# A change to a kernel

A Trainium2 kernel in raw Bass. Each change is traced through the code before it is run; then its result is given, and at the end why.

## The inputs

From the reference program:

~~~python
kernel_name = 'mk_gnn_preln_d1_gnn_r8_98e71b'
_drawn_inputs = setup_inputs
def setup_inputs(seed: int=0):
    np.random.seed(seed)
    _w = jnp.asarray
    def _rec_inputs():
        import jax
        import jax.numpy as jnp
        _gk = jax.random.key(seed)
        x = -0.0005121 + 1.001 * jax.random.normal(jax.random.fold_in(_gk, 1), (12500, 64), jnp.float32)
        _s = jax.random.randint(jax.random.fold_in(_gk, 2), (100000,), 0, 12500, jnp.int32)
        _d = jax.random.randint(jax.random.fold_in(_gk, 3), (100000,), 0, 12500, jnp.int32)
        _loop = jnp.arange(12500, dtype=jnp.int32)
        src = jnp.concatenate([_s, _d, _loop])
        dst = jnp.concatenate([_d, _s, _loop])
        _o = jnp.argsort(dst, stable=True)
        src = src[_o]
        dst = dst[_o]
        edge_weight1 = jax.random.uniform(jax.random.fold_in(_gk, 12), (212500, 1), jnp.float32, 0.0, 0.999999)
        return (x, src, dst, edge_weight1)
    x, src, dst, edge_weight1 = _rec_inputs()
    def _L0_gnn_setup():
        import jax, jax.numpy as jnp
        import numpy as np
        N_NODES = 6250
        N_EDGES = 100000
        NODE_NF = 64
        HIDDEN_NF = 128
        def _linear_params(key, fan_in, fan_out):
            kw, kb = jax.random.split(key)
            bound = 1.0 / np.sqrt(fan_in)
            W = jax.random.uniform(kw, (fan_in, fan_out), minval=-bound, maxval=bound, dtype=jnp.float32)
            b = jax.random.uniform(kb, (fan_out,), minval=-bound, maxval=bound, dtype=jnp.float32)
            return (W, b)
        key = jax.random.key(seed)
        ks = jax.random.split(key, 8)
        h = jax.random.normal(ks[0], (N_NODES, NODE_NF), dtype=jnp.float32)
        row = jax.random.randint(ks[1], (N_EDGES,), 0, N_NODES)
        col = jax.random.randint(ks[2], (N_EDGES,), 0, N_NODES)
        dist = jax.random.uniform(ks[3], (N_EDGES, 1), dtype=jnp.float32)
        eW1, eb1 = _linear_params(ks[4], 2 * NODE_NF + 1, HIDDEN_NF)
        eW2, eb2 = _linear_params(ks[5], HIDDEN_NF, HIDDEN_NF)
        nW1, nb1 = _linear_params(ks[6], HIDDEN_NF + NODE_NF, HIDDEN_NF)
        nW2, nb2 = _linear_params(ks[7], HIDDEN_NF, NODE_NF)
        return {'h': h, 'row': row, 'col': col, 'dist': dist, 'eW1': eW1, 'eb1': eb1, 'eW2': eW2, 'eb2': eb2, 'nW1': nW1, 'nb1': nb1, 'nW2': nW2, 'nb2': nb2}
    _L0_gnn_all = _L0_gnn_setup()
    _L0_gnn_in = {k: v for k, v in _L0_gnn_all.items() if k in ('eW1', 'eb1', 'eW2', 'eb2', 'nW1', 'nb1', 'nW2', 'nb2')}
    del _L0_gnn_all
    return {'x': x, 'src': src, 'dst': dst, 'edge_weight1': edge_weight1, 'L0_gnn_eW1': _L0_gnn_in['eW1'], 'L0_gnn_eb1': _L0_gnn_in['eb1'], 'L0_gnn_eW2': _L0_gnn_in['eW2'], 'L0_gnn_eb2': _L0_gnn_in['eb2'], 'L0_gnn_nW1': _L0_gnn_in['nW1'], 'L0_gnn_nb1': _L0_gnn_in['nb1'], 'L0_gnn_nW2': _L0_gnn_in['nW2'], 'L0_gnn_nb2': _L0_gnn_in['nb2']}
def setup_inputs(seed=0):
    import zlib
    import numpy as np
    out = dict(_drawn_inputs(seed))
    spreads = {}
    factors = {'edge_weight1': 43.543, 'L0_gnn_eb1': 2.706, 'L0_gnn_nb1': 4.602}
    for name, (base, spread) in spreads.items():
        noise = np.random.default_rng([zlib.crc32(name.encode()), seed]).standard_normal(out[name].shape)
        drawn = base * np.exp(spread * noise) if base else spread * noise
        out[name] = jnp.asarray(drawn.astype(out[name].dtype))
    for name, factor in factors.items():
        out[name] = (out[name] * factor).astype(out[name].dtype)
    return out
~~~

## The kernel

This version passes the check below. Parts that the changes do not touch are left out, as marked.

~~~python
import concourse.bass as bass
from concourse import mybir
from contextlib import ExitStack
N, NF, HF = 12500, 64, 128
E = 212500
P = 128
NB = (N + P - 1) // P
NPAD = NB * P
LAST = N - (NB - 1) * P
NBIN = NB + 1
C = 1664
LASTC = E - (P - 1) * C
# ... lines 13 to 29 stand in the diff
def gnn(nc, x, src, dst, ew, eW1, eb1, eW2, eb2, nW1, nb1, nW2, nb2, out):
    fp32, bf16, i32 = mybir.dt.float32, mybir.dt.bfloat16, mybir.dt.int32
    ALU, ACT, AX = mybir.AluOpType, mybir.ActivationFunctionType, mybir.AxisListType
    ds = bass.ds
    rec_d = nc.dram_tensor("rec_d", (TRASH + NS * CH, R * 4), i32).ap()
    rows_d = rec_d[0:TRASH, :].rearrange("c (r w) -> (c r) w", w=4)
    q_d = nc.dram_tensor("q_d", (NPAD, HF), fp32).ap()
    hT_d = nc.dram_tensor("hT_d", (NF, NPAD), fp32).ap()
    with ExitStack() as ctx:
        def sb(name, shape, dt):
            return ctx.enter_context(nc.sbuf_tensor(name, shape, dt))
        def sem(name):
            return ctx.enter_context(nc.semaphore(name))
        iof = sb("iof", [P, P], fp32)
        iob = sb("iob", [P, P], bf16)
        pidx = sb("pidx", [P, 1], fp32)
        identf = sb("identf", [P, P], fp32)
# ... lines 47 to 53 stand in the diff
        W1ab = sb("W1ab", [NF, 2, HF], fp32)
        c_bc = sb("c_bc", [P, HF], fp32)
        b2_bc = sb("b2_bc", [P, HF], fp32)
        b2s = sb("b2s", [P, 3, HF], bf16)
        b2r = sb("b2r", [P, HF], fp32)
        msk = sb("msk", [P, 3], fp32)
        B2 = sb("B2", [P, U, HF], bf16)
# ... lines 61 to 67 left out
        P3all = sb("P3", [P, 3 * NPAD], bf16)
        P3 = [P3all[:, q * NPAD:(q + 1) * NPAD] for q in range(3)]
        XA = P3all[:, 0:2 * NB * NF].bitcast(fp32).rearrange("p (b f) -> p b f", f=NF)
        HA = P3all[0:NF, 2 * NB * NF:2 * NB * NF + 2 * NPAD].bitcast(fp32)
        BIG = sb("BIG", [P, NPAD], fp32)
        AGG = BIG
        def part(a, n):
            return BIG[:, a:a + n]
        VAL = part(0, 2 * C).rearrange("p (c w) -> p c w", w=2)
        SRC = part(2 * C, C).bitcast(i32)
        DST = part(3 * C, C).bitcast(i32)
        AO = [part(2 * C + k * GC * P, GC * P).rearrange("p (c a) -> p c a", a=P) for k in range(4)]
        o1 = 2 * C + 4 * GC * P
        BV = [part(o1 + k * 16 * CW, 16 * CW).rearrange("p (c v b) -> p c v b", v=2, b=CW) for k in range(2)]
        assert o1 + 32 * CW <= 4 * C
        o1 = 4 * C
# ... lines 84 to 98 stand in the diff
        o1 = 4 * C
        OA = [P3all[:, o1 + j * CG * 8:o1 + (j + 1) * CG * 8].rearrange("p (c h) -> p c h", h=8) for j in range(2)]
        o1 += 2 * CG * 8
        OB = [P3all[:, o1 + j * CG * 16:o1 + (j + 1) * CG * 16].rearrange("p (c l) -> p c l", l=16) for j in range(2)]
        o1 += 2 * CG * 16
        M1 = P3all[0:32, o1:o1 + 512].bitcast(fp32).rearrange("p (s j l) -> p s j l", j=4, l=16)
        MK = P3all[0:32, o1 + 512:o1 + 640].bitcast(fp32).rearrange("p (j l) -> p j l", l=16)
        RR = P3all[0:32, o1 + 640:o1 + 768].bitcast(fp32).rearrange("p (s l) -> p s l", l=16)
        HMK = P3all[0:32, o1 + 768:o1 + 1024].bitcast(fp32).rearrange("p (h l) -> p h l", l=16)
        HM = [P3all[0:32, o1 + 1024 * j:o1 + 1024 * (j + 1)].bitcast(fp32) for j in (1, 2)]
        BT = sb("BT", [1, NT], i32)
        BK = sb("BK", [P, C], bf16)
        GA = sb("GA", [P, 4 * U * HF], fp32)
        used = [0]
        def ga(shape, dt):
            o, used[0] = used[0], used[0] + shape[1]
# ... lines 115 to 122 stand in the diff
        nI = ga([P, NS], i32)
        ccT = ga([P, NS], fp32)
        lbT = ga([P, NS], fp32)
        lbR = ga([P, NS], fp32)
        gA = [ga([P, NS], fp32) for j in range(2)]
        dl = ga([P, NS], fp32)
        dd = ga([P, NS], fp32)
        dd3 = sb("dd3", [P, NS, 3], bf16)
        dsum = sb("dsum", [P, CHB], fp32)
        SI = ga([P, NS], fp32)
        lbn = ga([P, NS], fp32)
        IDX = [ga([P, CHB], i32) for k in range(4)]
        cl = ga([P, 8], fp32)
        cli = ga([P, 1], i32)
        POS = [ga([P, 2 * SC], fp32) for k in range(2)]
        AF = [ga([P, 2 * SC], fp32) for k in range(2)]
        AFn = [ga([P, 2 * SC], fp32) for k in range(2)]
        BF = [ga([P, 2 * SC], fp32) for k in range(2)]
        PI = ga([P, 2 * SC], i32)
        i1 = ga([P, 2 * SC], i32)
        i2 = ga([P, 2 * SC], i32)
        i3 = ga([P, 2 * SC], i32)
        pki = ga([P, CW], i32)
        shi = ga([P, CW], i32)
        CB = 7
        NCH = NB // CB
        XC = [sb(f"XC{j}", [P, CB, NF], fp32) for j in range(2)]
        XM = sb("XM", [P, CB, NF], fp32)
        SQ = sb("SQ", [P, CB, NF], fp32)
        H = [sb(f"H{j}", [P, CB, NF], fp32) for j in range(2)]
        st = sb("st", [P, 4, CB], fp32)
        HT = [sb(f"HT{j}", [NF, CB * P], fp32) for j in range(2)]
        QS = [sb(f"QS{j}", [P, CB, HF], fp32) for j in range(2)]
# ... lines 156 to 163 stand in the diff
        E2 = [ED[:, (6 + k) * 512:(7 + k) * 512] for k in range(2)]
        F1 = E1 + E2
        IOJ = ED[:, 0:CH]
        IR = (NT + 15) // 16
# ... lines 168 to 177 stand in the diff
        s_x = [sem(f"s_x{j}") for j in range(2)]
        s_hq = [sem(f"s_hq{j}") for j in range(2)]
        s_rec = [sem(f"s_rec{k}") for k in range(4)]
        s_g = [sem(f"s_g{k}") for k in range(4 * U)]
        QB = 12
        NQ = (NB + QB - 1) // QB
        s_fx = [sem(f"s_fx{k}") for k in range(NQ)]
        s_v = sem("s_v")
        NW = 12
        def blocks(g, engine):
            return nc.values_load_multi_w_load_instructions(
                BT[0:1, ds(g * U, U)], engines=[engine], min_val=0, max_val=(NB - 1) * P,
                skip_runtime_bounds_check_because="BT is clipped to them when it is made")[1]
# ... lines 191 to 202 stand in the diff
                t0 = 14 + 28 * q
                for name, off, f in parts:
                    if off is None:
                        for b in range(CB):
                            at.setdefault(t0 + 10 + 3 * b + name, []).append((f, q, b))
                    else:
                        at.setdefault(t0 + off, []).append((f, q, None))
            return at
        nchunk = [min(4, NB - 4 * q) for q in range((NB + 3) // 4)]
        full = (P - 1) * C
# ... lines 213 to 228 left out
        def _(e):
            e.wait_ge(s["ms"], 3)
            for t, a in ((SRC, src), (DST, dst)):
                for r0, r1 in ((0, 112), (112, P - 1)):
                    e.dma_start(t[r0:r1, :], a[r0 * C:r1 * C].rearrange("(p c) -> p c", c=C)).then_inc(s["ed"], 16)
                e.dma_start(t[P - 1:P, 0:LASTC], a[full:E].rearrange("(p c) -> p c", c=LASTC)).then_inc(s["ed"], 16)
# ... lines 235 to 252 left out
            for q in range(NCH):
                ge(e, s["xm"], q - 1)
                if q == NCH - 1:
                    e.wait_ge(s["ms"], 4)
# ... lines 257 to 260 left out
            for k in range(4):
                e.wait_ge(s[f"scat{k}"], 16 * CHB * (NS // 4))
# ... lines 263 to 276 left out
            e.wait_ge(s["z1"], NG)
# ... lines 278 to 287 left out
        def _(e):
            e.memset(SRC, NB * P).then_inc(s["ms"], 1)
            e.memset(DST, 0).then_inc(s["ms"], 1)
            e.memset(TWv, 0.0).then_inc(s["ms"], 1)
            e.iota(iof[:, :], pattern=[[1, P]], base=0, channel_multiplier=0,
                   allow_small_or_imprecise_dtypes=True).then_inc(s["io"], 1)
            e.iota(pidx[:, :], pattern=[[0, 1]], base=0, channel_multiplier=1,
                   allow_small_or_imprecise_dtypes=True).then_inc(s["io"], 1)
            e.memset(ones[:, :], 1.0).then_inc(s["io"], 1)
            e.memset(onesf[:, :], 1.0).then_inc(s["io"], 1)
            e.memset(onef[:, :], 1.0).then_inc(s["io"], 1)
            iv = INI.rearrange("p (r w) -> p r w", w=4)
            e.memset(INI, 0).then_inc(s["cst"], 1)
            e.wait_ge(s["cst"], 1)
            e.memset(iv.bitcast(fp32)[:, :, 0:1], -1.0).then_inc(s["ini"], 1)
            for t, pat, b0, cm in ((SI[:, :], [[CH, NS]], TRASH, 0), (DCI, [[CH // 2, NS], [P, CHB]], TRASH // 2, 1),
                                   (IOT, [[1, NG]], 0, 0), (IOJ, [[1, CH]], 0, 0)):
                e.iota(t, pattern=pat, base=b0, channel_multiplier=cm,
                       allow_small_or_imprecise_dtypes=True).then_inc(s["io"], 1)
            e.wait_ge(s["zero"], 16 * 16)
            for q in range(NS):
                e.wait_ge(s["rec"], q + 1)
# ... lines 310 to 315 left out
            def gather(i, k):
                g = i * 4 + k
                for u in range(U):
# ... lines 319 to 322 left out
                    e.indirect_dma_start(G[k * U + u], None, q_d,
                                         bass.IndirectOffsetOnAxis(ap=RB[k][:, u, 1:2], axis=0))\
                     .then_inc(s_g[k * U + u], 16)
            for k in range(4):
                gather(0, k)
            with e.Fori(1, NG // 4) as i:
                for k in range(4):
                    gather(i, k)
            for k in range(NG % 4):
                gather(NG // 4, k)
        @block.vector
        def _(e):
            own = [0]
            def link(ins):
                own[0] += 1
                ins.then_inc(s_v, 1)
                e.wait_ge(s_v, own[0])
            def mark(ins):
                own[0] += 1
                ins.then_inc(s_v, 1)
                return own[0]
            e.wait_ge(s["io"], 5)
# ... lines 345 to 351 stand in the diff
            e.tensor_scalar(cl[:, 2:3], pidx[:, :], float(NB), None, ALU.is_equal)
            link(e.tensor_scalar(DM[:, :], iof[:, :], cl[:, 0:1], None, ALU.is_equal))
            link(e.tensor_tensor(DM[:, :], identf[:, :], DM[:, :], ALU.subtract))
            link(e.tensor_copy(hpi[:, 0:1], pidx[:, :]))
            link(e.tensor_single_scalar(hpi[:, 1:2], hpi[:, 0:1], 7, op=ALU.bitwise_and))
            link(e.tensor_single_scalar(hpi[:, 0:1], hpi[:, 0:1], 3, op=ALU.arith_shift_right))
            link(e.tensor_copy(hp[:, :], hpi[:, :]))
            iof4 = iof[0:32, 0:4].rearrange("p (j l) -> p j l", l=1).broadcast_to([32, 4, 16])
            link(e.tensor_scalar(MK, iof4, hp[0:32, 0:1], None, ALU.is_equal))
            iof8 = iof[0:32, 0:8].rearrange("p (j l) -> p j l", l=1).broadcast_to([32, 8, 16])
            link(e.tensor_scalar(HMK, iof8, hp[0:32, 1:2], None, ALU.is_equal))
            for k in range(4):
                link(e.memset(REC[k], 0))
            e.wait_ge(s["ed"], 96)
# ... lines 366 to 369 left out
            def counts(r):
                e.wait_ge(s["f1"], 2 * r + 2)
# ... lines 372 to 375 left out
                e.tensor_tensor(HM[r % 2].rearrange("p (s h l) -> p s h l", s=4, h=8),
                                HMK.rearrange("p (s h) l -> p s h l", s=1).broadcast_to([32, 4, 8, 16]),
                                RR.rearrange("p s (h l) -> p s h l", h=1).broadcast_to([32, 4, 8, 16]), ALU.mult)\
                 .then_inc(s["rr"], 1)
            for g in range(C // CG):
                j = g % 2
                ge(e, s["f1"], g - 1)
                for o, v, w in ((OA[j], HI, 8), (OB[j], LO, 16)):
                    ins = e.tensor_tensor(
# ... lines 385 to 387 left out
                ins.then_inc(s["o1"], 1)
# ... lines 389 to 393 left out
            e.wait_ge(s["hc"], NS)
# ... lines 395 to 397 left out
            e.sem_inc(s["cc"], 1)
# ... lines 399 to 410 left out
            e.sem_inc(s["tl"], 1)
            e.wait_ge(s["lb"], 1)
            link(e.tensor_copy(lbT[:, :], banks[3][:, 0:NS]))
            link(e.tensor_scalar(lbR[:, :], lbT[:, :], float(R), None, ALU.mult))
            link(e.tensor_scalar(lbn[:, :], lbT[:, :], -1.0, 0.5, ALU.mult, ALU.add))
            e.sem_inc(s["dq"], 1)
            link(e.tensor_tensor(dl[:, :], gs[:, :], lbT[:, :], ALU.subtract))
            e.wait_ge(s["tb"], 1)
            link(e.tensor_copy(cl[:, 5:6], banks[4][:, 0:1]))
            link(e.tensor_tensor(cl[:, 6:7], cl[:, 5:6], cl[:, 4:5], ALU.add))
            link(e.tensor_scalar(cl[:, 5:6], cl[:, 5:6], float(CPT), None, ALU.mult))
            link(e.tensor_scalar(dl[:, :], dl[:, :], cl[:, 5:6], cl[:, 1:2], ALU.add, ALU.mult))
            e.wait_ge(s["io"], 9)
            link(e.scalar_tensor_tensor(out=dl[:, :], in0=SI[:, :], scalar=cl[:, 2:3], in1=dl[:, :],
                                        op0=ALU.mult, op1=ALU.add))
            e.sem_inc(s["df"], 1)
            e.wait_ge(s["df"], 2)
            link(e.tensor_copy(dd[:, :], banks[3][:, 0:NS]))
            for k in range(3):
# ... lines 430 to 455 stand in the diff
                link(e.tensor_copy(PI[:, :], POS[k][:, :]))
                e.tensor_scalar(i1[:, :], PI[:, :], LR, P - 1, ALU.arith_shift_right, ALU.bitwise_and)
                e.tensor_scalar(i2[:, :], PI[:, :], 7 + LR, LR, ALU.arith_shift_right, ALU.logical_shift_left)
                link(e.tensor_single_scalar(i3[:, :], PI[:, :], R - 1, op=ALU.bitwise_and))
                e.tensor_copy(AF[k][:, :], i1[:, :])
                e.tensor_scalar(AFn[k][:, :], i1[:, :], -1.0, None, ALU.mult)
                e.tensor_tensor(BF[k][:, :], i2[:, :], i3[:, :], ALU.add).then_inc(s["ps"], 1)
            def colhot(m):
# ... lines 464 to 470 stand in the diff
                e.wait_ge(s["vw"], 1)
                ge(e, s["so"], 2 * (m - 1))
                c = 8 * m
                e.tensor_tensor(BV[m % 2], OHB[m % 2].rearrange("p c (v b) -> p c v b", v=1).broadcast_to([P, 8, 2, CW]),
                                VAL[:, c:c + 8, :].rearrange("p c (v b) -> p c v b", b=1).broadcast_to([P, 8, 2, CW]),
                                ALU.mult).then_inc(s["bv"], 1)
            def rowhot(v):
                e.wait_ge(s["ps"], v // NU + 1)
                ge(e, s["so"], v - 3)
                o = v % NU * GC
                e.tensor_scalar(AO[v % 4][:, 0, :], iof[:, :], AF[v // NU % 2][:, o:o + 1], None, ALU.is_equal)\
                 .then_inc(s["a0"], 1)
            def records(q):
                k = q % 4
                if q >= 4:
                    e.wait_ge(s[f"scat{k}"], 16 * CHB * (q // 4))
                rec = REC[k].rearrange("p (b w) -> p b w", w=4)
                z = banks[2 + q % 2]
                e.wait_ge(s["so"], 8 * (q + 1))
                m1 = mark(e.tensor_copy(pki[:, :], z[:, 0:CW]))
                e.wait_ge(s["dd"], q + 1)
                m0 = mark(e.tensor_reduce(dsum[:, :], banks[4][:, 0:3 * CHB].rearrange("p (m k) -> p m k", k=3),
                                          axis=AX.X, op=ALU.add))
                e.tensor_copy(rec[:, :, 2:3].bitcast(fp32), z[:, CW:2 * CW].rearrange("p (b w) -> p b w", w=1))\
                 .then_inc(s["up"], 1)
                e.wait_ge(s_v, m1)
                m2 = mark(e.tensor_single_scalar(shi[:, :], pki[:, :], 14, op=ALU.arith_shift_right))
                e.tensor_single_scalar(rec[:, :, 1:2], pki[:, :].rearrange("p (b w) -> p b w", w=1), 16383,
                                       op=ALU.bitwise_and)
                e.wait_ge(s_v, m0)
                e.scalar_tensor_tensor(out=IDX[k][:, :], in0=dsum[:, :], scalar=0.5, in1=DCI[:, q, :],
                                       op0=ALU.mult, op1=ALU.add).then_inc(s["dr"], 1)
                e.wait_ge(s_v, m2)
                e.tensor_scalar(rec[:, :, 0:1].bitcast(fp32), shi[:, :].rearrange("p (b w) -> p b w", w=1), -1.0,
                                None, ALU.add).then_inc(s["rec"], 1)
            def tile_blocks(k, half):
# ... lines 507 to 513 stand in the diff
                    link(e.tensor_scalar(BT[0:1, k * NG:(k + 1) * NG], banks[4][0:1, 0:NG],
                                         float(NB - 1), float(HF), ALU.min, ALU.mult))
            def bc(t):
                return t.rearrange("p (b f) -> p b f", f=1).broadcast_to([P, CB, NF])
            def norm1(q, _):
                X = XC[q % 2]
                nx = sum(16 * (1 + (r == NCH - 1)) for r in range(q % 2, q + 1, 2))
                e.wait_ge(s_x[q % 2], nx)
                link(e.tensor_reduce(st[:, 0, :], X[:, :, :], axis=AX.X, op=ALU.add))
                link(e.tensor_scalar(st[:, 1, :], st[:, 0, :], 1.0 / NF, None, ALU.mult))
                link(e.tensor_tensor(XM[:, :, :], X[:, :, :], bc(st[:, 1, :]), ALU.subtract))
                e.sem_inc(s["xm"], 1)
                if q == NCH - 3:
                    e.memset(X[:, CB - 1, :], 0.0).then_inc(s["ms"], 1)
                link(e.tensor_tensor(SQ[:, :, :], XM[:, :, :], XM[:, :, :], ALU.mult))
                link(e.tensor_reduce(st[:, 2, :], SQ[:, :, :], axis=AX.X, op=ALU.add))
                e.tensor_scalar(st[:, 2, :], st[:, 2, :], 1.0 / NF, EPS, ALU.mult, ALU.add).then_inc(s["var"], 1)
            def norm2(q, _):
                e.wait_ge(s["rt"], q + 1)
                link(e.reciprocal(st[:, 3, :], st[:, 3, :]))
                link(e.tensor_tensor(XM[:, :, :], XM[:, :, :], bc(st[:, 3, :]), ALU.mult))
                ge(e, s["t1"], q - 1)
                e.tensor_scalar(H[q % 2][:, :, :], XM[:, :, :], 0.0, None, ALU.max).then_inc(s["h"], 1)
            def rest1(q, b):
# ... lines 538 to 540 left out
                e.tensor_tensor(RS[B % 2][:, :], banks[5][:, 0:HF], P3[0][:, o:o + HF],
                                ALU.subtract).then_inc(s["r1"], 1)
            def rest2(q, b):
                B = q * CB + b
                o = HF * B
                e.wait_ge(s["p2c"], B + 1)
                e.tensor_tensor(P3[2][:, o:o + HF], RS[B % 2][:, :],
# ... lines 548 to 566 stand in the diff
                    rowhot(v)
                if 0 <= v < NR and v % 2 == 0:
                    colval(v // 2)
                if v >= -1 and v % 2 == 1 and v + 1 < NR:
                    colhot((v + 1) // 2)
                if v >= 8 and v % 8 == 2:
# ... lines 573 to 580 left out
            for q in range(3):
                e.tensor_scalar(msk[:, q:q + 1], pidx[:, :], float(q), None, ALU.is_equal)
# ... lines 583 to 592 left out
            for k in range(4):
                e.wait_ge(s[f"scat{k}"], 16 * CHB * (NS // 4))
            e.memset(AGG[:, OREC:NPAD], 0.0).then_inc(s["ad"], 1)
            def build(g, k, n):
# ... lines 597 to 599 left out
                for u in range(U):
                    ins = e.tensor_scalar(OHb[k][:, u, :], iob[:, :], RB[k][:, u, 0:1].bitcast(fp32),
                                          None, ALU.is_equal)
                ins.then_inc(s["oh"], 1)
            def weigh(i, k):
                for u in range(U):
                    e.wait_ge(s_g[k * U + u], i * 16 + 16)
                    ins = e.scalar_tensor_tensor(out=G[k * U + u], in0=c_bc[:, :],
                                                 scalar=RB[k][:, u, 2:3].bitcast(fp32),
                                                 in1=G[k * U + u], op0=ALU.mult, op1=ALU.add)
                ins.then_inc(s["st"], 1)
            def add(g, k):
                e.wait_ge(s["ap"], g + 1)
                vs = blocks(g, mybir.EngineType.DVE)
                for u, v in enumerate(vs):
                    e.wait_ge(s["ad"], g * U + (u + 1))
                    e.tensor_tensor(AGG[:, ds(v, P)], banks[6 + k % 2][:, u * P:(u + 1) * P],
                                    AGG[:, ds(v, P)], ALU.add).then_inc(s["ad"], 1)
# ... lines 618 to 635 left out
            def bias(q):
                a, b = q * QB, min(NB, (q + 1) * QB)
                e.wait_ge(s_fx[q], 32 + 16 * (b == NB))
                for lo, hi, rows in ((a, min(b, NB - 1), P), (NB - 1, b, LAST)):
                    if lo < hi:
                        nbb = nb2_bc[0:rows, :].rearrange("p (a f) -> p a f", a=1).broadcast_to([rows, hi - lo, NF])
                        e.tensor_tensor(XA[0:rows, lo:hi, :], XA[0:rows, lo:hi, :], nbb, ALU.add).then_inc(s["fb"], 1)
            for q in range(NQ):
                bias(q)
            for q, nb in enumerate(nchunk):
                e.wait_ge(s["fu"], q + 1)
                a = 4 * q
                e.wait_ge(s["fb"], min(NQ, (a + nb - 1) // QB + 1) + (a + nb == NB))
                z = banks[4 + q % 3][:, 0:nb * NF].rearrange("p (b f) -> p b f", f=NF)
                full_b = nb - (a + nb == NB)
                if full_b:
                    ins = e.tensor_tensor(XA[:, a:a + full_b, :], z[:, 0:full_b, :], XA[:, a:a + full_b, :], ALU.add)
                if full_b < nb:
                    ins = e.tensor_tensor(XA[0:LAST, NB - 1, :], z[0:LAST, full_b, :], XA[0:LAST, NB - 1, :], ALU.add)
                ins.then_inc(s["fo"], 1)
# ... lines 656 to 661 stand in the diff
                    e.matmul(banks[2][:, 4 * r + k:4 * r + k + 1], HM[r % 2][:, k * P:(k + 1) * P], onesf[0:32, 0:1],
                             start=True, stop=True).then_inc(s["hc"], 1)
            for q in range(NS):
                g, h = q // 2, q % 2
                e.wait_ge(s["o1"], g + 1)
                if q % 4 == 0:
                    ge(e, s["rr"], q // 4 - 1)
                for m in range(8):
                    c = SC * h + m * 4
                    last = e.matmul(banks[q // 4 % 2][0:32, q % 4 * 64:q % 4 * 64 + 64],
# ... lines 672 to 674 left out
                if h:
                    last.then_inc(s["f1"], 1)
                if q % 4 == 3 and q > 4:
                    total(q // 4 - 1)
            total(NS // 4 - 1)
            e.wait_ge(s["cc"], 1)
            e.matmul(banks[3][:, 0:NS], Lf[:, :], ccT[:, :], start=True, stop=True).then_inc(s["lb"], 1)
            e.wait_ge(s["tl"], 1)
# ... lines 683 to 721 stand in the diff
                    ge(e, s["up"], q - 1)
                e.wait_ge(s["bv"], v // 2 + 1)
                e.wait_ge(s["a0"], v // 2 + 1)
                e.wait_ge(s["a1"], v + 1)
                for k in range(GC):
                    last = e.matmul(banks[2 + q % 2][:, 0:2 * CW], AO[v % 4][:, k, :],
                                    BV[v // 2 % 2][:, v % 2 * GC + k, :, :].rearrange("p v b -> p (v b)"),
                                    start=(v % 8 == 0 and k == 0), stop=(v % 8 == 7 and k == GC - 1))
                last.then_inc(s["so"], 1)
            def chunks(q):
                e.wait_ge(s["mm"], 2 * q + 2)
                ge(e, s["dr"], q)
                for m in range(CHB):
                    last = e.matmul(banks[4][:, 3 * m:3 * m + 3], MM[0:NBIN, m * P:(m + 1) * P], dd3[0:NBIN, q, :],
                                    start=True, stop=True)
                last.then_inc(s["dd"], 1)
            def flip(q, hb):
                if hb == 0:
                    e.wait_ge(s["w"], 16 * 11)
                    e.wait_ge(s["h"], q + 1)
                    ge(e, s["r1"], CB * q)
                    ge(e, s["qc"], CB * q)
                else:
                    e.wait_ge(s["ht"], 2 * q + 1)
                for b in range(4 * hb, min(CB, 4 * hb + 4)):
                    last = e.matmul(banks[5][0:NF, (b - 4 * hb) * P:(b - 4 * hb + 1) * P],
                                    H[q % 2][:, b, :], identf[:, :], start=True, stop=True)
                last.then_inc(s["t1"] if hb else s["hd"], 1)
            def pq(q, b):
                B = q * CB + b
                e.wait_ge(s["ht"], 2 * (q + 1))
                ge(e, s["r1"], B)
                ge(e, s["qc"], B)
                e.matmul(banks[5][:, 0:2 * HF], HT[q % 2][:, b * P:(b + 1) * P],
                         W1ab[:, :, :].rearrange("p a b -> p (a b)"), start=True, stop=True).then_inc(s["pq"], 1)
# ... lines 757 to 765 stand in the diff
                    place(v - 2)
                if 0 <= v < NR and v % 8 == 4:
                    chunks(v // 8)
                if 2 <= t < 14 and (t - 2) % 3 == 0:
# ... lines 770 to 776 stand in the diff
            def mA(g, k):
                e.wait_ge(s["oh"], g + 1)
                ge(e, s["oT"], g - 1)
                tp = TPb[k % 2]
                for u in range(U):
                    last = e.transpose(tp[:, u * P:(u + 1) * P], OHb[k][:, u, :], identb[:, :])
                last.then_inc(s["tp"], 1)
            def mB(g, k):
                vs = blocks(g, mybir.EngineType.PE)
                e.wait_ge(s["oT"], g + 1)
                e.wait_ge(s["st"], g + 1)
                ge(e, s["e1"], g - 1)
                for u, v in enumerate(vs):
                    z = banks[2 + k % 2][:, u * P:(u + 1) * P]
                    e.matmul(z, G[k * U + u], identf[:, :], start=True, stop=False)
                    for q in range(3):
                        last = e.matmul(z, P3[q][:, ds(v, HF)], OHT[k % 2][:, u * P:(u + 1) * P],
                                        start=False, stop=(q == 2))
                last.then_inc(s["z1"], 1)
            def mC(g, k):
# ... lines 797 to 800 left out
                for u in range(U):
                    last = e.matmul(z[:, u * HF:(u + 1) * HF], E1[k % 2][:, u * P:(u + 1) * P], W2[:, :],
                                    start=False, stop=(u == U - 1))
                last.then_inc(s["z2"], 1)
            def mD(g, k):
                e.wait_ge(s["e2"], g + 1)
                e.wait_ge(s["of"], g + 1)
                ge(e, s["ad"], (g - 1) * U + 1)
                for u in range(U):
                    last = e.matmul(banks[6 + k % 2][:, u * P:(u + 1) * P], E2[k % 2][:, u * HF:(u + 1) * HF],
                                    OHf[k][:, u, :], start=True, stop=True)
                last.then_inc(s["ap"], 1)
            e.wait_ge(s["p3"], NB)
            e.wait_ge(s["qc"], NB)
# ... lines 815 to 850 left out
            def outer(r):
# ... lines 852 to 855 left out
                for b in range(nchunk[r]):
                    last = e.matmul(banks[4 + r % 3][:, b * NF:(b + 1) * NF], F1[r % 4][:, b * P:(b + 1) * P],
                                    nW2s[:, :], start=True, stop=True)
                last.then_inc(s["fu"], 1)
# ... lines 860 to 866 left out
        def _(e):
            e.wait_ge(s["ms"], 3)
            ewf = ew.rearrange("n a -> (n a)")
            for r0, r1 in ((0, 112), (112, P - 1)):
                e.dma_start(TWv[r0:r1, :], ewf[r0 * C:r1 * C].rearrange("(p c) -> p c", c=C)).then_inc(s["edc"], 16)
            e.dma_start(TWv[P - 1:P, 0:LASTC], ewf[full:E].rearrange("(p c) -> p c", c=LASTC)).then_inc(s["edc"], 16)
# ... lines 873 to 884 stand in the diff
                o = v % NU * GC
                for k in range(v % 2 == 0, GC):
                    ins = e.activation(AB[v % 2][:, k, :], iof[:, :], ACT.Abs,
                                       bias=AFn[v // NU % 2][:, o + k:o + k + 1])
                ins.then_inc(s["ab"], 1)
            def rowhot(v):
                e.wait_ge(s["ab"], v + 1)
                ge(e, s["so"], v - 3)
                k = int(v % 2 == 0)
                e.activation(AO[v % 4][:, k:GC, :], AB[v % 2][:, k:GC, :], ACT.Relu, scale=-1.0, bias=onesf[:, 0:1])\
                 .then_inc(s["a1"], 1)
            def chunksign(q, h):
                if h == 0:
                    ge(e, s["dd"], q)
                c = slice(h * (CHB // 2) * P, (CHB // 2) * P if h == 0 else CH)
                e.activation(MM[0:NBIN, c], IOJ[0:NBIN, c], ACT.Sign, bias=lbn[0:NBIN, q:q + 1]).then_inc(s["mm"], 1)
# ... lines 901 to 903 left out
            def tohT(q, hb):
# ... lines 905 to 910 left out
                e.activation(HT[q % 2][:, hb * 512:hb * 512 + n], banks[5][0:NF, 0:n], ACT.Copy).then_inc(s["ht"], 1)
            def split1(q, b):
# ... lines 913 to 917 left out
                e.activation(QS[q % 2][:, b, :], z[:, HF:2 * HF], ACT.Copy).then_inc(s["qc"], 1)
            def split2(q, b):
# ... lines 920 to 922 left out
                e.activation(P3[1][:, o:o + HF], RS[B % 2][:, :], ACT.Copy).then_inc(s["p2c"], 1)
            node = node_steps(((0, 2, root), (0, 7, lambda q, _: tohT(q, 0)), (0, 9, lambda q, _: tohT(q, 1)),
                               (1, None, split1), (3, None, split2)))
            e.wait_ge(s["edc"], 48)
            e.activation(VAL[:, :, 1:2], TWv.rearrange("p (c w) -> p c w", w=1), ACT.Copy).then_inc(s["vw"], 1)
            base(0)
            for t in range(NR + OFF + 3):
                v = t - OFF
                if t % NU == NU - 4 and t < NR - NU:
                    base(t // NU + 1)
                if 0 <= v < NR:
# ... lines 934 to 942 stand in the diff
                    f(q, b)
# ... lines 944 to 952 stand in the diff
                e.activation(E1[k % 2], banks[2 + k % 2][:, :], ACT.Silu, bias=eb1c[:, :]).then_inc(s["e1"], 1)
            def silu2(g, k):
                e.wait_ge(s["z2"], g + 1)
                ge(e, s["ap"], g - 1)
                e.activation(E2[k % 2], banks[4 + k % 2][:, :], ACT.Silu).then_inc(s["e2"], 1)
            e.wait_ge(s["w"], 16 * 11)
# ... lines 959 to 963 left out
            with e.Fori(1, NG // 4) as i:
# ... lines 965 to 995 left out
~~~

## The check

Each version is built for the chip and then run in the instruction-level simulator with its race detector on. The run must end, and the outputs must be finite and agree with the reference within bounds. A version can fail by a data race, a semaphore race, a deadlock, NaN or inf, wrong values, a read of memory that it has not written, or a refusal by the build. The simulator fills memory that was never written with NaN and refuses most reads of bytes that still belong to an earlier tile.

## Change 1, to the kernel above

~~~diff
--- before.py
+++ after.py
@@ -13,17 +13,20 @@
 GC = 4
 SC = 32
 NS = C // SC
-LR = 1
+LR = 2
 R = 1 << LR
 CHB = (SC * P + NBIN * (R - 1)) // (R * P) + 1
 CH = CHB * P
 CW = CHB * R
 U = 4
-NG = 449
+NG = 469
 NT = NG * U
 TRASH = NT * P // R
 CPT = P // R
 EPS = 1e-5
+BIGR = 8192
+OFFC = BIGR >> (7 + LR) << LR
+HC = SC // 2
 def ge(eng, sem, val):
     if not isinstance(val, int) or val > 0:
         eng.wait_ge(sem, val)
@@ -47,7 +50,9 @@
         identb = sb("identb", [P, P], bf16)
         ones = sb("ones", [P, P], bf16)
         onef = sb("onef", [1, 1], fp32)
-        Lm = sb("Lm", [P, P], bf16)
+        LmM = sb("LmM", [P, P], bf16)
+        Um = sb("Um", [P, P], bf16)
+        NMI = sb("NMI", [P, P], bf16)
         onesf = sb("onesf", [P, P], fp32)
         hp = sb("hp", [P, 2], fp32)
         hpi = sb("hpi", [P, 2], i32)
@@ -84,15 +89,16 @@
         OHB = [part(o1 + k * 8 * CW, 8 * CW).rearrange("p (c b) -> p c b", b=CW) for k in range(2)]
         o1 += 16 * CW
         T32 = part(o1, C).bitcast(i32)
-        MM = BIG[:, o1:o1 + CH].bitcast(bf16)[:, 0:CH]
-        o1 += CH // 2
         AB = [part(o1 + k * GC * P, GC * P).rearrange("p (c a) -> p c a", a=P) for k in range(2)]
         o1 += 2 * GC * P
-        SCR = part(o1, 2 * GC * NBIN).rearrange("p (k c b) -> p k c b", k=2, b=NBIN)
-        o1 += 2 * GC * NBIN
         OREC = o1
         REC = [part(o1 + k * CW * 4, CW * 4).bitcast(i32) for k in range(4)]
-        assert o1 + 16 * CW <= NPAD
+        o1 += 16 * CW
+        HOT = SC * NBIN
+        OHA = part(NPAD - HOT, HOT).bitcast(bf16)
+        assert max(o1, 4 * C + 16 * CW + C) <= NPAD - HOT
+        OHS = sb("OHS", [P, 2 * HOT], bf16)
+        OH = [t.rearrange("p (r u b) -> p r u b", r=4, b=NBIN) for t in (OHA, OHS[:, :])]
         TWv = P3all[:, 0:2 * C].bitcast(fp32)
         CG = 64
         HI, LO = (P3all[:, a * C:(a + 1) * C] for a in (2, 3))
@@ -115,8 +121,6 @@
             assert used[0] <= 4 * U * HF
             t = GA[:, o:o + shape[1]]
             return t if dt == fp32 else t.bitcast(dt)
-        OH = [[sb(f"OH{j}_{k}", [P, GC, NBIN], bf16) for k in range(4)] for j in range(2)]
-        CY = [[sb(f"CY{j}_{k}", [P, 2, NBIN], bf16) for k in range(2)] for j in range(2)]
         Lf = ga([P, P], fp32)
         DM = ga([P, P], fp32)
         LB = [ga([P, P], fp32) for j in range(2)]
@@ -156,8 +160,8 @@
         RS = [sb(f"RS{j}", [P, HF], fp32) for j in range(2)]
         RB = [sb(f"RB{k}", [P, U, 4], i32) for k in range(4)]
         G = [GA[:, k * HF:(k + 1) * HF] for k in range(4 * U)]
-        OHb = [sb(f"OHb{k}", [P, U, P], bf16) for k in range(4)]
-        OHT = [sb(f"OHT{k}", [P, U * P], bf16) for k in range(2)]
+        OHb = [OHS[:, k * 512:(k + 1) * 512].rearrange("p (u a) -> p u a", a=P) for k in range(4)]
+        OHT = [OHS[:, 2048 + k * 512:2048 + (k + 1) * 512] for k in range(2)]
         ED = sb("ED", [P, 8 * 512], fp32)
         OHf = [ED[:, k * 512:(k + 1) * 512].rearrange("p (u a) -> p u a", a=P) for k in range(4)]
         E1 = [ED[:, (4 + k) * 512:(5 + k) * 512] for k in range(2)]
@@ -168,10 +172,13 @@
         INI = ED[:, 3072:3072 + IR * 4].bitcast(i32)
         DCI = ED[:, CH:CH + NS * CHB].rearrange("p (s m) -> p s m", m=CHB)
         IOT = ED[:, 3584:3584 + NG]
-        MT = OHb[1]
+        o1 = CH + NS * CHB
+        MM = ED[:, o1:o1 + CH // 2].bitcast(bf16)
+        MT = ED[:, o1 + CH // 2:o1 + CH // 2 + 256].bitcast(bf16)
+        assert o1 + CH // 2 + 256 <= 3072
         banks = [ctx.enter_context(nc.psum_tensor(f"bk{i}", [P, 512], fp32)) for i in range(8)]
         TPb = [banks[k][:, :].bitcast(bf16)[:, 0:512] for k in range(2)]
-        names = ("rr hc fb cst io w ms ed edc o1 f1 cc lb tl tb df dq m mb o2 p2 tt lbb cr ch cy vw ps bv a0 ab a1 so mm dd dr up rec "
+        names = ("rr hc fb cst io w ms ed edc o1 f1 cc lb tl tb df dq m mb o2 p2 tt lbb bi cm vw ps bv a0 ab a1 so mm dd dr up rec "
                  "xm sq h t1 ht pq p1 r1 p2c p3 qc fin htd qd ini scat0 scat1 scat2 scat3 "
                  "gt oh st ad tp z1 z2 ap oT of e1 e2 zero var rt hd fz fu fo fd outs one").split()
         s = {n: sem("s_" + n) for n in names}
@@ -191,12 +198,10 @@
         block = ctx.enter_context(nc.Block())
         NU = 2 * SC // GC
         NR = NS // 2 * NU
-        WC = GC * NBIN
         OFF = NU + 2
-        def unit(n):
-            return n // NU * 2 + n % 2, n % NU // 2 * GC
-        def carries(n):
-            return n // NU * (NU - 2) + n % NU
+        def batch(b):
+            return b // 8, b % 2 * 2 + b % 8 // 4, b % 4 // 2 * 8
+        LEAD = 14
         def node_steps(parts):
             at = {}
             for q in range(NCH):
@@ -345,7 +350,10 @@
             link(e.tensor_copy(iob[:, :], iof[:, :]))
             e.tensor_scalar(identf[:, :], iof[:, :], pidx[:, :], None, ALU.is_equal)
             e.tensor_scalar(identb[:, :], iof[:, :], pidx[:, :], None, ALU.is_equal)
-            e.tensor_scalar(Lm[:, :], iof[:, :], pidx[:, :], None, ALU.is_gt)
+            e.tensor_scalar(LmM[:, :], iof[:, :], pidx[:, :], None, ALU.is_gt)
+            e.tensor_scalar(Um[:, :], iof[:, :], pidx[:, :], None, ALU.is_le)
+            link(e.tensor_scalar(NMI[:, :], iof[:, :], pidx[:, :], -float(BIGR), ALU.is_equal, ALU.mult))
+            e.tensor_tensor(LmM[:, :], LmM[:, :], NMI[:, :], ALU.subtract).then_inc(s["cm"], 1)
             e.tensor_scalar(Lf[:, :], iof[:, :], pidx[:, :], None, ALU.is_gt)
             link(e.tensor_scalar(cl[:, 0:1], pidx[:, :], 1.0, None, ALU.add))
             e.tensor_scalar(cl[:, 1:2], pidx[:, :], float(NB), None, ALU.is_lt)
@@ -430,26 +438,18 @@
                 link(e.tensor_copy(dd3[:, :, k], dd[:, :]))
                 if k < 2:
                     link(e.tensor_tensor(dd[:, :], dd[:, :], dd3[:, :, k], ALU.subtract))
-            iota_b = iob[:, 0:NBIN].rearrange("p (a w) -> p a w", a=1).broadcast_to([P, GC, NBIN])
-            def onehot(n):
-                q, c = unit(n)
-                c += q * SC
-                bk = BK[:, c:c + GC].rearrange("p (c w) -> p c w", w=1).broadcast_to([P, GC, NBIN])
-                e.tensor_tensor(OH[n % 2][n // 2 % 4][:, :, :], iota_b, bk, ALU.is_equal).then_inc(s["o2"], 1)
-            def ranks(n):
-                q, c = unit(n)
-                o = n % 2 * SC + c
-                e.wait_ge(s["o2"], n + 1)
-                e.wait_ge(s["p2"], n + 1)
-                for k in range(GC):
-                    ins = e.tensor_tensor_reduce(SCR[:, n % 2, k, :], banks[n % 2][:, k * NBIN:(k + 1) * NBIN],
-                                                 OH[n % 2][n // 2 % 4][:, k, :], 1.0, 0.0, ALU.mult, ALU.add,
-                                                 POS[n // NU % 2][:, o + k:o + k + 1])
-                ins.then_inc(s["tt"], 1)
-            def carry(n):
-                cy = CY[n % 2][(n // 2 + 1) % 2]
-                e.wait_ge(s["ch"], carries(n) + 1)
-                e.tensor_tensor(cy[:, 1, :], banks[6 + n % 2][:, 0:NBIN], cy[:, 0, :], ALU.subtract).then_inc(s["cy"], 1)
+            iota_b = iob[:, 0:NBIN].rearrange("p (a w) -> p a w", a=1).broadcast_to([P, 8, NBIN])
+            def onehot(b):
+                i, r, u = batch(b)
+                c = (2 * i + r // 2) * SC + r % 2 * HC + u
+                bk = BK[:, c:c + 8].rearrange("p (c w) -> p c w", w=1).broadcast_to([P, 8, NBIN])
+                e.tensor_tensor(OH[i % 2][:, r, u:u + 8, :], iota_b, bk, ALU.is_equal).then_inc(s["o2"], 1)
+            def ranks(t):
+                i, u = t // NU, t % NU
+                e.wait_ge(s["p2"], t + 1)
+                e.tensor_reduce(POS[i % 2].rearrange("p (r u) -> p r u", u=NU)[:, :, u],
+                                banks[i % 2][:, 0:4 * NBIN].rearrange("p (r b) -> p r b", b=NBIN),
+                                axis=AX.X, op=ALU.max).then_inc(s["tt"], 1)
             def places(i):
                 k = i % 2
                 e.wait_ge(s["tt"], NU * (i + 1))
@@ -464,7 +464,7 @@
                 k, o = m // (NU // 2) % 2, m % (NU // 2) * 8
                 e.wait_ge(s["ps"], m // (NU // 2) + 1)
                 link_m[m] = mark(e.tensor_tensor(
-                    OHB[m % 2], iof[:, 0:CW].rearrange("p (a w) -> p a w", a=1).broadcast_to([P, 8, CW]),
+                    OHB[m % 2], iof[:, OFFC:OFFC + CW].rearrange("p (a w) -> p a w", a=1).broadcast_to([P, 8, CW]),
                     BF[k][:, o:o + 8].rearrange("p (c w) -> p c w", w=1).broadcast_to([P, 8, CW]), ALU.is_equal))
             def colval(m):
                 e.wait_ge(s_v, link_m[m])
@@ -507,7 +507,7 @@
                 if half == 0:
                     if k:
                         link(e.tensor_scalar(cl[:, 6:7], cl[:, 6:7], -float(NG), None, ALU.add))
-                    e.tensor_scalar(MT[0:NB, :, :].rearrange("p a b -> p (a b)")[:, 0:NG], IOT[0:NB, :],
+                    e.tensor_scalar(MT[0:NB, 0:NG], IOT[0:NB, :],
                                     cl[0:NB, 6:7], None, ALU.is_ge).then_inc(s["m"], 1)
                 else:
                     e.wait_ge(s["mb"], k + 1)
@@ -548,19 +548,17 @@
                                 P3[1][:, o:o + HF], ALU.subtract).then_inc(s["p3"], 1)
             node = node_steps(((0, 0, norm1), (0, 4, norm2), (2, None, rest1), (4, None, rest2)))
             link_m = {}
-            onehot(0)
-            onehot(1)
+            for b in range(LEAD // 2):
+                onehot(b)
             link(e.tensor_scalar(T32, SRC, P - 1, 14, ALU.bitwise_and, ALU.logical_shift_left))
             link(e.tensor_tensor(T32, T32, DST, ALU.add))
             link(e.tensor_scalar(VAL[:, :, 0:1], T32.rearrange("p (c w) -> p c w", w=1), 16384.0, None, ALU.add))
             for t in range(NR + OFF + 3):
                 v = t - OFF
-                if t + 2 < NR:
-                    onehot(t + 2)
-                if t < NR and t % NU < NU - 2:
-                    carry(t)
                 if t < NR:
                     ranks(t)
+                if t % 2 == 0 and t + LEAD < NR:
+                    onehot((t + LEAD) // 2)
                 if t % NU == NU - 1 and t < NR:
                     places(t // NU)
                 if 0 <= v < NR and v % 2 == 0:
@@ -656,6 +654,7 @@
         @block.tensor
         def _(e):
             e.wait_ge(s["io"], 5)
+            e.wait_ge(s["cm"], 1)
             def total(r):
                 e.wait_ge(s["rr"], r + 1)
                 for k in range(4):
@@ -683,39 +682,28 @@
             e.matmul(banks[4][:, 0:1], Lf[:, :], cl[:, 4:5], start=True, stop=True).then_inc(s["tb"], 1)
             e.wait_ge(s["df"], 1)
             e.matmul(banks[3][:, 0:NS], DM[:, :], dl[:, :], start=True, stop=True).then_inc(s["df"], 1)
-            def base(n):
-                if unit(n)[1] == 0:
-                    e.wait_ge(s["lbb"], n // NU * 2 + n % 2 + 1)
-                    return [(LB[n % 2], identf[:, 0:NBIN])]
-                e.wait_ge(s["cy"], carries(n - 2) + 1)
-                return [(identb, CY[n % 2][n // 2 % 2][:, h, :]) for h in range(2)]
-            def carry(n):
-                parts = base(n)
-                oh = OH[n % 2][n // 2 % 4][:, :, :].rearrange("p a b -> p (a b)")
-                if n >= NU and unit(n)[1] == 0:
-                    e.wait_ge(s["cy"], carries(n - 4) + 1)
-                e.wait_ge(s["o2"], n + 1)
-                for h, (w, c) in enumerate(parts):
-                    e.matmul(banks[6 + n % 2][:, 0:NBIN], w[:, :], c, start=(h == 0), stop=False)
-                for k in range(GC):
-                    last = e.matmul(banks[6 + n % 2][:, 0:NBIN], ones[:, :], oh[:, k * NBIN:(k + 1) * NBIN],
-                                    start=False, stop=(k == GC - 1))
-                last.then_inc(s["cr"], 1)
-            def ladder(n):
-                z = banks[n % 2]
-                oh = OH[n % 2][n // 2 % 4][:, :, :].rearrange("p a b -> p (a b)")
-                parts = base(n)
-                e.wait_ge(s["o2"], n + 1)
-                ge(e, s["tt"], n - 1)
-                for h, (w, c) in enumerate(parts):
-                    e.matmul(z[:, 0:WC].rearrange("p (c b) -> p c b", b=NBIN), w[:, :],
-                             c.rearrange("p (a b) -> p a b", a=1).broadcast_to([P, GC, NBIN]),
-                             start=(h == 0), stop=False)
-                e.matmul(z[:, 0:WC], Lm[:, :], oh, start=False, stop=False)
-                for k in range(1, GC):
-                    last = e.matmul(z[:, k * NBIN:WC], ones[:, :], oh[:, 0:WC - k * NBIN],
-                                    start=False, stop=(k == GC - 1))
-                last.then_inc(s["p2"], 1)
+            def ladder(t):
+                i, u = t // NU, t % NU
+                z = banks[i % 2][:, 0:4 * NBIN].rearrange("p (r b) -> p r b", b=NBIN)
+                oh = OH[i % 2]
+                e.wait_ge(s["o2"], 8 * i + (6 if u < 8 else 8))
+                ge(e, s["tt"], t)
+                if u == 0:
+                    e.wait_ge(s["lbb"], 2 * i + 2)
+                    for j in range(2):
+                        last = e.matmul(z[:, 2 * j:2 * j + 2, :], LB[j][:, :],
+                                        identf[:, 0:NBIN].rearrange("p (a b) -> p a b", a=1).broadcast_to([P, 2, NBIN]),
+                                        start=(j == 0), stop=False, skip_group_check=True)
+                    last.then_inc(s["bi"], 1)
+                    for c in range(HC):
+                        e.matmul(z.rearrange("p (s j) b -> p s j b", j=2)[:, :, 1, :], ones[:, :],
+                                 oh.rearrange("p (s j) u b -> p s j u b", j=2)[:, :, 0, c, :],
+                                 start=False, stop=False, skip_group_check=True)
+                else:
+                    e.matmul(z, NMI[:, :], oh[:, :, u - 1, :], start=False, stop=False, skip_group_check=True)
+                    e.matmul(z, Um[:, :], oh[:, :, u - 1, :], start=False, stop=False, skip_group_check=True)
+                e.matmul(z, LmM[:, :], oh[:, :, u, :], start=False, stop=(u == NU - 1), skip_group_check=True)\
+                 .then_inc(s["p2"], 1)
             def place(v):
                 q = v // 8
                 if v % 8 == 0:
@@ -757,9 +745,6 @@
             node = node_steps(((0, 6, lambda q, _: flip(q, 0)), (0, 8, lambda q, _: flip(q, 1)), (0, None, pq)))
             for t in range(NR + OFF + 3):
                 v = t - OFF
-                for n in ((0, 1) if t == 0 else (t + 1,)):
-                    if n < NR and n % NU < NU - 2:
-                        carry(n)
                 if t < NR:
                     ladder(t)
                 if 0 <= v - 2 < NR:
@@ -770,7 +755,7 @@
                     k = (t - 2) // 3
                     e.wait_ge(s["m"], k + 1)
                     e.matmul(banks[4][0:1, 0:NG], ones[0:NB, 0:1],
-                             MT[0:NB, :, :].rearrange("p a b -> p (a b)")[:, 0:NG],
+                             MT[0:NB, 0:NG],
                              start=True, stop=True).then_inc(s["mb"], 1)
                 for f, q, b in node.get(t, ()):
                     f(q, b)
@@ -873,12 +858,9 @@
             def base(i):
                 e.wait_ge(s["dq"], 1)
                 for j in range(2):
-                    ge(e, s["p2"], NU * (i - 1) + j + 1)
+                    ge(e, s["bi"], i)
                     e.activation(LB[j][:, :], onesf[:, :], ACT.Copy, scale=lbR[:, 2 * i + j:2 * i + j + 1])\
                      .then_inc(s["lbb"], 1)
-            def carry(n):
-                e.wait_ge(s["cr"], carries(n) + 1)
-                e.activation(CY[n % 2][(n // 2 + 1) % 2][:, 0, :], banks[6 + n % 2][:, 0:NBIN], ACT.Copy).then_inc(s["ch"], 1)
             def away(v):
                 e.wait_ge(s["ps"], v // NU + 1)
                 ge(e, s["a1"], v - 1)
@@ -934,9 +916,6 @@
                     away(v)
                 if 0 <= v - 1 < NR:
                     rowhot(v - 1)
-                for n in ((0, 1) if t == 0 else (t + 1,)):
-                    if n < NR and n % NU < NU - 2:
-                        carry(n)
                 if 0 <= v < NR and v % 8 in (1, 2):
                     chunksign(v // 8, v % 8 - 1)
                 for f, q, b in node.get(t, ()):
@@ -944,9 +923,9 @@
             def tcopy(g, k):
                 e.wait_ge(s["tp"], g + 1)
                 ge(e, s["z1"], g - 1)
-                e.activation(OHT[k % 2][:, :], TPb[k % 2], ACT.Copy).then_inc(s["oT"], 1)
+                e.activation(OHT[k % 2], TPb[k % 2], ACT.Copy).then_inc(s["oT"], 1)
                 ge(e, s["ap"], g - 3)
-                e.activation(OHf[k], OHb[k][:, :, :], ACT.Copy).then_inc(s["of"], 1)
+                e.activation(OHf[k], OHb[k], ACT.Copy).then_inc(s["of"], 1)
             def silu1(g, k):
                 e.wait_ge(s["z1"], g + 1)
                 ge(e, s["z2"], g - 1)
~~~

### Trace

1. The diff in order.
- Constants: LR=2, R=4, so CHB=(4096+297)//512+1=9, CH=1152, CW=36. NG=469, NT=1876, TRASH=60032, OFFC=8192>>9<<2=64, HC=16.
- Masks: LmM, Um and NMI (bf16) replace Lm.
- BIG: MM and SCR leave, REC moves down, OHA takes the top. OHS is a new tensor, OHb and OHT become views of it, and OH and CY go.
- ED: MM and MT move in. Semaphores bi and cm replace cr, ch, cy.
- DVE: cm setup; onehot in batches of 8 columns; ranks by max; carry goes; colhot reads `iof[:, OFFC:OFFC+CW]`.
- PE: a running ladder in banks i%2; banks 6 and 7 carries go.
- ACT: base waits on bi; carry goes.

2. BIG columns. VAL, SRC and DST end at 6656. BV ends at 5376+1152=6528, within 4C. OHB ends at 7232. T32 is 7232..8896, AB 7232..8256, REC 8256..8832. OHA starts at 12544-3168=9376, so the assert holds (8896). T32 now covers all of REC, which it did not before. `link(e.memset(REC[k], 0))` runs before T32 is written, so does the lost zero matter? `records` rewrites words 0, 1 and 2 of every entry. Word 3 keeps finite T32 bits. The printed RB readers take `0:1`, `1:2` and `2:3` only, so word 3 is not consumed. The T32 read by VAL precedes every `records` write on the same DVE queue, with many linked instructions between.

3. ED columns. IOJ 0..1152, DCI to 1152+468=1620, MM to 2196, MT to 2452, INI 3072..3544 (IR=118), IOT 3584..4053 of 4096. MT has 512 bf16 columns for 469. E1[0] (2048..2560) and OHf (0..2048) overlay MM, MT and DCI later. `chunks` reads MM on PE before any `mA`, and ACT writes OHf only after `e.wait_ge(s["tp"], g + 1)`. DCI's DVE reader precedes `build`. No overlap is live.

4. SBUF bytes per partition. Removed: OH 8×792, CY 4×396, OHb and OHT 6144, Lm 256: 14320. Added: masks 768, OHS 12672, BT 320: 13760, and dsum shrinks by 32. GA loses 32 columns in IDX and gains 4. The total falls.

5. Masks. `e.tensor_scalar(LmM...)` and Um are not linked, but the linked NMI after them is on the same in-order DVE queue. This is the form places uses for i1 and i2 before the linked i3. LmM-NMI is strict-lower plus 8192 on the diagonal, exact in bf16. PE waits `s["cm"]`, raised by the last of these. DVE needs only `io` for it, so this wait closes.

6. Ladder arithmetic, u=0. LB[j] carries lbR[b] into all rows of z[2j:2j+2]. j=0 has start=True, which per the Trainium skill's PSUM page clears the bits of the whole bank. j=1 writes disjoint columns with clear bits and overwrites. The 16 `ones` matmuls add the first half's counts to j=1 of both tiles: z is "(s j)", and r=2s+j agrees with `c = (2 * i + r // 2) * SC + r % 2 * HC + u`. LmM adds the lower-partition count and 8192 at the own bin. At u=1, NMI takes the 8192 off and Um (m<=k) adds the rest of column 0. The sum is then base plus the whole column, so the scheme is exact in fp32. Moving size is 4×99=396, under 512.

7. Does the max pick the own bin? Other bins hold at most about 4608, below 8192, and every lane has one hot bin of 99. The POS view "(r u)" gives r*16+u=32s+16j+u, the column order that `AF[...][:, o:o+1]` reads. With the offset, i1=(8192>>2)&127 contributes 0, i2 contributes 64, and i3 contributes 0. `iof[:, 64:100]` matches BF 64..99 and lies inside 128 columns.

8. onehot order. batch: b%8=0..7 gives (r,u)=(0,0),(2,0),(0,8),(2,8),(1,0),(3,0),(1,8),(3,8). At u=0, `8*i+6` covers r=0 and 2 fully (needed by the 16 column sums) and r=1, 3 for u<8; u>=8 waits for 8. Before the loop 7 batches exist. t=0 issues b=7, t=12 issues b=13 (o2=14, enough for ladder 16), t=400 issues b=207, the last of 208. Nothing starves.

9. OH reuse. b=16 writes OH[0] at t=18 after ranks(18) waited p2>=19. TensorE matmuls complete in program order by the skill's TensorE page, so ladders 0..15 are done. OHb in OHS is written after ranks(415) waited p2>=416. OHT is written by ACT after tp, which is behind the ladder on PE.

10. PSUM conflict: does PE write a bank while DVE reads it? `ge(e, s["tt"], t)` holds ladder(t) until ranks(t-1) has completed, and ranks(t) waits p2>=t+1. The bank alternates only at a new i. Ladder 0 against the earlier reads of banks 0 and 1 is closed by total's `rr` wait. The skill allows a synchronised read in mid-group.

11. LB. base(i) waits bi>=i, raised after both LB matmuls of i-1; ladder waits lbb>=2i+2. ACT's base(1) at t=12 needs bi=1 from ladder(0). The last is t=396, base(25). The bi and lbb waits cannot form a cycle.

12. Tighter coupling as deadlock? DVE in step t runs ranks(t) first, needing ladder(t), the first item of PE step t, which needs ranks(t-1). Later DVE items look back: colhot at odd v needs so=v-1, which is place(v-2), in PE step t after ladder(t). Its bv, a0 and a1 come from earlier steps. records(0) needs place(7), issued at v=9. The order is acyclic.

13. R-dependent tail. rec_d has 60032+52*1152=119936 rows; rows_d has 1876*128 entries. The DCI halves, 30016 and 576, are exact. Worst padding, 3×52×98=15288 records, gives about 1780 tiles plus at most one per block, about 1876, while the expected need is near 1770. 469%4=1, as 449%4=1, so the loop remainder keeps its shape. The lines computing ccT and gs and the scatter are left out; the verdict rests on the printed use of R and CPT.

14. AGG: `e.memset(AGG[:, OREC:NPAD], 0.0)` now clears 8256..12544, with OHA inside it; it follows the scat waits and ranks(415). The memset of the lower part is left out.

15. Weighing: the riskiest new access is DVE's mid-group read of the running bank, closed by `ge(e, s["tt"], t)` with `e.wait_ge(s["p2"], t + 1)`. Next is T32 over REC, harmless since word 3 is not consumed. No failure was found, so a pass is the forecast. The remaining doubt is in the omitted lines and the builder's view of the long open group.

Verdict before the run: it passes the check (chance of passing: 80 in 100).

### Result

The version passed the check. It also gave the right result on a Trainium2 chip.

## Why change 1 passed

A near version failed with a data race:

~~~text
RaceCondition: Single-core race (core 0)
WRITE(BIG) without proper synchronization with prior op WRITE(BIG) which is DVE instruction #157, but this WRITE is only synchronized with DVE instructions through #156.
Prior Instruction I-2193 : DVE TensorTensor wait:S[s_v]>=77 out=[dt.bfloat16@BIG_set+17664:[[25088, 128], [1, 792]]] in=[dt.bfloat16@iob_set:[[128, 128], [0, 8], [1, 99]], dt.bfloat16@BK_set:[[1664, 128], [1, 8], [0, 99]]] op=AluOpType.is_equal  update:S[s_o2]++1
[cut]
~~~

From that version to this one:

~~~diff
--- before.py
+++ after.py
@@ -96,6 +96,6 @@
         o1 += 16 * CW
         HOT = SC * NBIN
-        OHA = part(o1, HOT).bitcast(bf16)
-        assert o1 + HOT <= NPAD
+        OHA = part(NPAD - HOT, HOT).bitcast(bf16)
+        assert max(o1, 4 * C + 16 * CW + C) <= NPAD - HOT
         OHS = sb("OHS", [P, 2 * HOT], bf16)
         OH = [t.rearrange("p (r u b) -> p r u b", r=4, b=NBIN) for t in (OHA, OHS[:, :])]
~~~

The delicate place is the top of BIG, where `OHA` is filled before `T32` is written. `onehot(b)` runs for seven batches ahead of the loop, unlinked, and then `link(e.tensor_scalar(T32, ...))` writes `part(o1, C)`, fp32 columns 7232 to 8896. `REC` ends at 8832, below the end of `T32`.

The near version put `OHA` at that `o1`. The message's prior write, `I-2193`, starts at bf16 offset 17664, which is column 8832, and covers 792 elements: `onehot(0)`. Columns 8832 to 8896 are shared. The second write is cut from the message; it is likely the `T32` write, ordered only through DVE instruction #156. That write would also replace the first 128 bf16 values of batch 0 with integers (effect not run).

In this version `OHA = part(NPAD - HOT, HOT)` starts at 12544-3168=9376, and `assert max(o1, 4 * C + 16 * CW + C) <= NPAD - HOT` now counts the end of `T32`, 8896, as well as 8832. In the kernel before the change, OH was made of separate `sb` tensors, so `T32` could not touch it.

The deciding rule is from the message: a DVE write needs synchronisation even with a prior DVE write to the same bytes. The Trainium skill's VectorE page measures the read-after-write case on one engine, not this one.

The trace in hindsight. Step 2 decided it: `OHA` at 9376 against `T32` ending at 8896. It did not say that the unlinked `onehot` calls come before the `T32` write.

Step 12 is false: "colhot at odd v needs so=v-1". The printed `colhot` waits only on `ps`; the `so` wait is in `colval` at even v, `2 * (m - 1)` = v-2, met by `place(v-3)` in PE step t-1.

Step 13 adds loosely: 1780 tiles plus one for each of 98 blocks is 1878, above `NT` = 1876. The step's conclusion still holds: records are padded to chunks of four, so rounding a block up to whole tiles of `CPT` = 32 chunks adds at most 31/32 of a tile, and the worst need is 1874 tiles.

Steps 7 (how `BK` is made), 10 (what `counts` reads) and 13 (ccT, gs) rest partly on left-out lines. The pass settles the doubt about the long open group for the builder and simulator, and the chip run gave right results.

To carry over. When buffers are repacked into one shared tensor, compare each new range with every temporary view there that outlives or overruns the running offset, and check whether same-engine VectorE writes to shared bytes are linked.
